# Rebased drain counters for the PSUM banks, and a new handshake for reuse of the output staging buffer

A Trainium2 kernel in raw Bass, reviewed for correctness before it was run.

## The reference

~~~python
import numpy as np
import jax
import jax.numpy as jnp
def _softmax(x, axis=-1):
    return jax.nn.softmax(x, axis=axis)
def _gelu(x):
    return jax.nn.gelu(x, approximate=True)
def _silu(x):
    return jax.nn.silu(x)
def _sigmoid(x):
    return jax.nn.sigmoid(x)
def _layernorm(x, axis=-1, eps=1e-05):
    m = jnp.mean(x, axis=axis, keepdims=True)
    v = jnp.var(x, axis=axis, keepdims=True)
    return (x - m) / jnp.sqrt(v + eps)
def _scatter_add(tgt, idx, src, axis=0):
    return tgt.at[idx].add(src)
def _segment_sum(src, seg, n):
    return jax.ops.segment_sum(src, seg, n)
kernel_name = 'mk_decoder_postln_d1_seqx_r8_62f7e4'
def setup_inputs(seed: int=0):
    np.random.seed(seed)
    _w = jnp.asarray
    def _rec_inputs():
        import jax
        import jax.numpy as jnp
        _rk = jax.random.key(seed)
        x = -0.0005847 + 1 * jax.random.normal(jax.random.fold_in(_rk, 1), (32, 128, 128), jnp.float32)
        _lenS = 128 - jax.random.randint(jax.random.fold_in(_rk, 7), (32,), 0, max(1, 128 // 4) + 1, jnp.int32)
        _lenS2 = 128 - jax.random.randint(jax.random.fold_in(_rk, 8), (32,), 0, max(1, 128 // 4) + 1, jnp.int32)
        _ctx_1024P = jax.random.normal(jax.random.fold_in(_rk, 11), (32, 16, 128), jnp.float32)
        _ctx_1024c = jax.random.dirichlet(jax.random.fold_in(_rk, 511), 0.3 * jnp.ones((16,), jnp.float32), (32, 128))
        _ctx_1024t = jnp.einsum('bsk,bkd->bsd', _ctx_1024c, _ctx_1024P)
        _ctx_1024t = _ctx_1024t * jax.lax.rsqrt(jnp.mean(jnp.square(_ctx_1024t)) + 1e-12) * 0.953939
        ctx_1024 = 2.81802e-05 + 1.00001 * (_ctx_1024t + 0.3 * jax.random.normal(jax.random.fold_in(_rk, 611), (32, 128, 128), jnp.float32))
        _validS = jnp.arange(128)[None, :] < _lenS[:, None]
        _validS2 = jnp.arange(128)[None, :] < _lenS2[:, None]
        _causal = jnp.tril(jnp.ones((128, 128), dtype=bool))
        mask_BxS2_ik1 = jnp.where(jnp.broadcast_to(_validS2[:, :], (32, 128)), 1, 0).astype(jnp.int32)
        return (x, ctx_1024, mask_BxS2_ik1)
    x, ctx_1024, mask_BxS2_ik1 = _rec_inputs()
    def _L0_attn_setup():
        import jax, jax.numpy as jnp
        import numpy as np
        B, N, D = (4, 256, 128)
        H, HD = (8, 64)
        FF = 512
        ETA = 0.1
        DT = 0.01
        GAMMA_FLOOR = 0.1
        EPS = 1e-05
        def layernorm(x, g, b):
            m = jnp.mean(x, -1, keepdims=True)
            v = jnp.var(x, -1, keepdims=True)
            return (x - m) * jax.lax.rsqrt(v + EPS) * g + b
        def _cf_scan(d):
            dT = jnp.swapaxes(d, 0, 1)
            def step(c, di):
                a = di - 1.0 / c
                return (a, a)
            _, rest = jax.lax.scan(step, dT[0], dT[1:])
            return jnp.swapaxes(jnp.concatenate([dT[:1], rest], 0), 0, 1)
        def bk_core_diag(V, gamma):
            d = jax.lax.complex(V + 2.0, -gamma)
            a = _cf_scan(d)
            b = _cf_scan(d[:, ::-1])[:, ::-1]
            G = 1.0 / (a + b - d)
            return jnp.stack([G.real, G.imag], axis=-1)
        def hebbian_scan(q, k, v, gamma):
            qT = jnp.transpose(q, (1, 0, 2, 3))
            kT = jnp.transpose(k, (1, 0, 2, 3))
            vT = jnp.transpose(v, (1, 0, 2, 3))
            gT = jnp.swapaxes(gamma, 0, 1)
            W0 = jnp.zeros((q.shape[0], H, HD, HD), dtype=q.dtype)
            def step(W, inp):
                q_t, k_t, v_t, g_t = inp
                decay = jnp.exp(-g_t * DT)[:, None, None, None]
                W = decay * W + ETA * (k_t[..., :, None] * v_t[..., None, :])
                o = jnp.einsum('bhd,bhde->bhe', q_t, W)
                return (W, o)
            _, outs = jax.lax.scan(step, W0, (qT, kT, vT, gT))
            return jnp.transpose(outs, (1, 0, 2, 3)).reshape(q.shape[0], q.shape[1], H * HD)
        key = jax.random.key(seed)
        ks = jax.random.split(key, 12)
        s = lambda fan: 1.0 / np.sqrt(fan)
        return {'x': jax.random.normal(ks[0], (B, N, D), jnp.float32), 'ln1_g': jnp.ones((D,), jnp.float32), 'ln1_b': jnp.zeros((D,), jnp.float32), 'ln2_g': jnp.ones((D,), jnp.float32), 'ln2_b': jnp.zeros((D,), jnp.float32), 'ln3_g': jnp.ones((D,), jnp.float32), 'ln3_b': jnp.zeros((D,), jnp.float32), 'w_pot': jax.random.normal(ks[1], (D, 2), jnp.float32) * s(D), 'b_pot': jnp.zeros((2,), jnp.float32), 'w_bk': jax.random.normal(ks[2], (2, D), jnp.float32) * s(2), 'b_bk': jnp.zeros((D,), jnp.float32), 'w_qkv': jax.random.normal(ks[3], (D, 3 * H * HD), jnp.float32) * s(D), 'b_qkv': jnp.zeros((3 * H * HD,), jnp.float32), 'w_out': jax.random.normal(ks[4], (H * HD, D), jnp.float32) * s(H * HD), 'b_out': jnp.zeros((D,), jnp.float32), 'w_ff1': jax.random.normal(ks[5], (D, FF), jnp.float32) * s(D), 'b_ff1': jnp.zeros((FF,), jnp.float32), 'w_ff2': jax.random.normal(ks[6], (FF, D), jnp.float32) * s(FF), 'b_ff2': jnp.zeros((D,), jnp.float32)}
    _L0_attn_all = _L0_attn_setup()
    _L0_attn_in = {k: v for k, v in _L0_attn_all.items() if k in ('ln1_g', 'ln1_b', 'ln2_g', 'ln2_b', 'ln3_g', 'ln3_b', 'w_pot', 'b_pot', 'w_bk', 'b_bk', 'w_qkv', 'b_qkv', 'w_out', 'b_out', 'w_ff1', 'b_ff1', 'w_ff2', 'b_ff2')}
    del _L0_attn_all
    def _L0_xattn_setup():
        import jax, jax.numpy as jnp
        import numpy as np
        DIM = 128
        NUM_HEADS = 16
        HEAD_DIM = DIM // NUM_HEADS
        SCALE = HEAD_DIM ** (-0.5)
        def _split_heads(x):
            B, L, _ = x.shape
            return x.reshape(B, L, NUM_HEADS, HEAD_DIM).transpose(0, 2, 1, 3)
        key = jax.random.key(seed)
        ks = jax.random.split(key, 12)
        B, Q, S = (4, 900, 512)
        inp = {'query_vectors': jax.random.normal(ks[0], (B, Q, DIM), jnp.float32), 'key_input_flatten': jax.random.normal(ks[1], (B, S, DIM), jnp.float32), 'value_input_flatten': jax.random.normal(ks[2], (B, S, DIM), jnp.float32), 'attention_mask': jax.random.randint(ks[3], (B, S), 0, 2, jnp.int32), 'Wq': jax.random.normal(ks[4], (DIM, DIM), jnp.float32) * 0.02, 'bq': jnp.zeros((DIM,), jnp.float32), 'Wk': jax.random.normal(ks[5], (DIM, DIM), jnp.float32) * 0.02, 'bk': jnp.zeros((DIM,), jnp.float32), 'Wv': jax.random.normal(ks[6], (DIM, DIM), jnp.float32) * 0.02, 'bv': jnp.zeros((DIM,), jnp.float32), 'Wo': jax.random.normal(ks[7], (DIM, DIM), jnp.float32) * 0.02, 'bo': jnp.zeros((DIM,), jnp.float32)}
        return inp
    _L0_xattn_all = _L0_xattn_setup()
    _L0_xattn_in = {k: v for k, v in _L0_xattn_all.items() if k in ('Wq', 'bq', 'Wk', 'bk', 'Wv', 'bv', 'Wo', 'bo')}
    del _L0_xattn_all
    def _L0_ffn_setup():
        import jax, jax.numpy as jnp
        import numpy as np
        B, S, H, M, E, K = (4, 256, 128, 512, 8, 2)
        key = jax.random.key(seed)
        ks = jax.random.split(key, 6)
        x = jax.random.normal(ks[0], (B, S, H), dtype=jnp.float32)
        Wr = jax.random.normal(ks[1], (E, H), dtype=jnp.float32) * (1.0 / np.sqrt(H))
        W1 = jax.random.normal(ks[2], (E, M, H), dtype=jnp.float32) * np.sqrt(2.0 / (H + M))
        b1 = jax.random.normal(ks[3], (E, M), dtype=jnp.float32) * 1e-06
        W2 = jax.random.normal(ks[4], (E, H, M), dtype=jnp.float32) * np.sqrt(2.0 / (H + M))
        b2 = jax.random.normal(ks[5], (E, H), dtype=jnp.float32) * 1e-06
        return {'x': x, 'Wr': Wr, 'W1': W1, 'b1': b1, 'W2': W2, 'b2': b2}
    _L0_ffn_all = _L0_ffn_setup()
    _L0_ffn_in = {k: v for k, v in _L0_ffn_all.items() if k in ('Wr', 'W1', 'b1', 'W2', 'b2')}
    del _L0_ffn_all
    return {'x': x, 'ctx_1024': ctx_1024, 'mask_BxS2_ik1': mask_BxS2_ik1, 'L0_attn_ln1_g': _L0_attn_in['ln1_g'], 'L0_attn_ln1_b': _L0_attn_in['ln1_b'], 'L0_attn_ln2_g': _L0_attn_in['ln2_g'], 'L0_attn_ln2_b': _L0_attn_in['ln2_b'], 'L0_attn_ln3_g': _L0_attn_in['ln3_g'], 'L0_attn_ln3_b': _L0_attn_in['ln3_b'], 'L0_attn_w_pot': _L0_attn_in['w_pot'], 'L0_attn_b_pot': _L0_attn_in['b_pot'], 'L0_attn_w_bk': _L0_attn_in['w_bk'], 'L0_attn_b_bk': _L0_attn_in['b_bk'], 'L0_attn_w_qkv': _L0_attn_in['w_qkv'], 'L0_attn_b_qkv': _L0_attn_in['b_qkv'], 'L0_attn_w_out': _L0_attn_in['w_out'], 'L0_attn_b_out': _L0_attn_in['b_out'], 'L0_attn_w_ff1': _L0_attn_in['w_ff1'], 'L0_attn_b_ff1': _L0_attn_in['b_ff1'], 'L0_attn_w_ff2': _L0_attn_in['w_ff2'], 'L0_attn_b_ff2': _L0_attn_in['b_ff2'], 'L0_xattn_Wq': _L0_xattn_in['Wq'], 'L0_xattn_bq': _L0_xattn_in['bq'], 'L0_xattn_Wk': _L0_xattn_in['Wk'], 'L0_xattn_bk': _L0_xattn_in['bk'], 'L0_xattn_Wv': _L0_xattn_in['Wv'], 'L0_xattn_bv': _L0_xattn_in['bv'], 'L0_xattn_Wo': _L0_xattn_in['Wo'], 'L0_xattn_bo': _L0_xattn_in['bo'], 'L0_ffn_Wr': _L0_ffn_in['Wr'], 'L0_ffn_W1': _L0_ffn_in['W1'], 'L0_ffn_b1': _L0_ffn_in['b1'], 'L0_ffn_W2': _L0_ffn_in['W2'], 'L0_ffn_b2': _L0_ffn_in['b2']}
def reference(x, ctx_1024, mask_BxS2_ik1, L0_attn_ln1_g, L0_attn_ln1_b, L0_attn_ln2_g, L0_attn_ln2_b, L0_attn_ln3_g, L0_attn_ln3_b, L0_attn_w_pot, L0_attn_b_pot, L0_attn_w_bk, L0_attn_b_bk, L0_attn_w_qkv, L0_attn_b_qkv, L0_attn_w_out, L0_attn_b_out, L0_attn_w_ff1, L0_attn_b_ff1, L0_attn_w_ff2, L0_attn_b_ff2, L0_xattn_Wq, L0_xattn_bq, L0_xattn_Wk, L0_xattn_bk, L0_xattn_Wv, L0_xattn_bv, L0_xattn_Wo, L0_xattn_bo, L0_ffn_Wr, L0_ffn_W1, L0_ffn_b1, L0_ffn_W2, L0_ffn_b2):
    import jax
    import jax.numpy as jnp
    def _L0_attn_ref(x, ln1_g, ln1_b, ln2_g, ln2_b, ln3_g, ln3_b, w_pot, b_pot, w_bk, b_bk, w_qkv, b_qkv, w_out, b_out, w_ff1, b_ff1, w_ff2, b_ff2):
        import jax, jax.numpy as jnp
        import numpy as np
        B, N, D = (4, 256, 128)
        H, HD = (8, 64)
        FF = 512
        ETA = 0.1
        DT = 0.01
        GAMMA_FLOOR = 0.1
        EPS = 1e-05
        def layernorm(x, g, b):
            m = jnp.mean(x, -1, keepdims=True)
            v = jnp.var(x, -1, keepdims=True)
            return (x - m) * jax.lax.rsqrt(v + EPS) * g + b
        def _cf_scan(d):
            dT = jnp.swapaxes(d, 0, 1)
            def step(c, di):
                a = di - 1.0 / c
                return (a, a)
            _, rest = jax.lax.scan(step, dT[0], dT[1:])
            return jnp.swapaxes(jnp.concatenate([dT[:1], rest], 0), 0, 1)
        def bk_core_diag(V, gamma):
            d = jax.lax.complex(V + 2.0, -gamma)
            a = _cf_scan(d)
            b = _cf_scan(d[:, ::-1])[:, ::-1]
            G = 1.0 / (a + b - d)
            return jnp.stack([G.real, G.imag], axis=-1)
        def hebbian_scan(q, k, v, gamma):
            qT = jnp.transpose(q, (1, 0, 2, 3))
            kT = jnp.transpose(k, (1, 0, 2, 3))
            vT = jnp.transpose(v, (1, 0, 2, 3))
            gT = jnp.swapaxes(gamma, 0, 1)
            W0 = jnp.zeros((q.shape[0], H, HD, HD), dtype=q.dtype)
            def step(W, inp):
                q_t, k_t, v_t, g_t = inp
                decay = jnp.exp(-g_t * DT)[:, None, None, None]
                W = decay * W + ETA * (k_t[..., :, None] * v_t[..., None, :])
                o = jnp.einsum('bhd,bhde->bhe', q_t, W)
                return (W, o)
            _, outs = jax.lax.scan(step, W0, (qT, kT, vT, gT))
            return jnp.transpose(outs, (1, 0, 2, 3)).reshape(q.shape[0], q.shape[1], H * HD)
        b, n, d = x.shape
        xn1 = layernorm(x, ln1_g, ln1_b)
        pot = xn1 @ w_pot + b_pot
        V = pot[..., 0]
        gamma = jax.nn.softplus(pot[..., 1]) + GAMMA_FLOOR
        bk_features = bk_core_diag(V, gamma)
        x = x + bk_features @ w_bk + b_bk
        xn2 = layernorm(x, ln2_g, ln2_b)
        qkv = (xn2 @ w_qkv + b_qkv).reshape(b, n, 3, H, HD)
        q, k, v = (qkv[:, :, 0], qkv[:, :, 1], qkv[:, :, 2])
        heb = hebbian_scan(q, k, v, gamma)
        x = x + heb @ w_out + b_out
        xn3 = layernorm(x, ln3_g, ln3_b)
        x = x + jax.nn.gelu(xn3 @ w_ff1 + b_ff1) @ w_ff2 + b_ff2
        return x
    def _L0_xattn_ref(query_vectors, key_input_flatten, value_input_flatten, attention_mask, Wq, bq, Wk, bk, Wv, bv, Wo, bo):
        import jax, jax.numpy as jnp
        import numpy as np
        DIM = 128
        NUM_HEADS = 16
        HEAD_DIM = DIM // NUM_HEADS
        SCALE = HEAD_DIM ** (-0.5)
        def _split_heads(x):
            B, L, _ = x.shape
            return x.reshape(B, L, NUM_HEADS, HEAD_DIM).transpose(0, 2, 1, 3)
        B, Q, D = query_vectors.shape
        q = _split_heads(query_vectors @ Wq.T + bq) * SCALE
        k = _split_heads(key_input_flatten @ Wk.T + bk)
        v = _split_heads(value_input_flatten @ Wv.T + bv)
        scores = jnp.einsum('bhqd,bhsd->bhqs', q, k)
        scores = scores + attention_mask.astype(scores.dtype)[:, None, None, :] * -100.0
        probs = jax.nn.softmax(scores, axis=-1)
        ctx = jnp.einsum('bhqs,bhsd->bhqd', probs, v)
        ctx = ctx.transpose(0, 2, 1, 3).reshape(B, Q, D)
        return ctx @ Wo.T + bo
    def _L0_ffn_ref(x, Wr, W1, b1, W2, b2):
        import jax, jax.numpy as jnp
        import numpy as np
        B, S, H, M, E, K = (4, 256, 128, 512, 8, 2)
        logits = jnp.einsum('bsh,eh->bse', x, Wr)
        probs = jax.nn.softmax(logits, axis=-1)
        top_v, top_i = jax.lax.top_k(probs, K)
        top_v = top_v / jnp.sum(top_v, axis=-1, keepdims=True)
        out = jnp.zeros_like(x)
        for e in range(E):
            w_e = jnp.sum(jnp.where(top_i == e, top_v, 0.0), axis=-1)
            h = jnp.einsum('bsh,mh->bsm', x, W1[e]) + b1[e]
            h = jax.nn.gelu(h, approximate=False)
            y = jnp.einsum('bsm,hm->bsh', h, W2[e]) + b2[e]
            out = out + y * w_e[..., None]
        return out
    x = _layernorm(x + _L0_attn_ref(x, L0_attn_ln1_g, L0_attn_ln1_b, L0_attn_ln2_g, L0_attn_ln2_b, L0_attn_ln3_g, L0_attn_ln3_b, L0_attn_w_pot, L0_attn_b_pot, L0_attn_w_bk, L0_attn_b_bk, L0_attn_w_qkv, L0_attn_b_qkv, L0_attn_w_out, L0_attn_b_out, L0_attn_w_ff1, L0_attn_b_ff1, L0_attn_w_ff2, L0_attn_b_ff2), axis=-1)
    x = _layernorm(x + _L0_xattn_ref(x, ctx_1024, ctx_1024, mask_BxS2_ik1, L0_xattn_Wq, L0_xattn_bq, L0_xattn_Wk, L0_xattn_bk, L0_xattn_Wv, L0_xattn_bv, L0_xattn_Wo, L0_xattn_bo), axis=-1)
    x = _layernorm(x + _L0_ffn_ref(x, L0_ffn_Wr, L0_ffn_W1, L0_ffn_b1, L0_ffn_W2, L0_ffn_b2), axis=-1)
    return x
_drawn_inputs = setup_inputs
def setup_inputs(seed=0):
    import zlib
    import numpy as np
    out = dict(_drawn_inputs(seed))
    spreads = {'L0_attn_ln1_g': (1.0, 0.2),
     'L0_attn_ln1_b': (0.0, 0.1),
     'L0_attn_ln2_g': (1.0, 0.2),
     'L0_attn_ln2_b': (0.0, 0.1),
     'L0_attn_ln3_g': (1.0, 0.2),
     'L0_attn_ln3_b': (0.0, 0.268),
     'L0_attn_b_pot': (0.0, 0.1),
     'L0_attn_b_bk': (0.0, 0.1),
     'L0_attn_b_qkv': (0.0, 0.1),
     'L0_attn_b_out': (0.0, 0.1),
     'L0_attn_b_ff1': (0.0, 0.27),
     'L0_attn_b_ff2': (0.0, 0.1),
     'L0_xattn_bq': (0.0, 0.8),
     'L0_xattn_bk': (0.0, 2.0),
     'L0_xattn_bv': (0.0, 0.1),
     'L0_xattn_bo': (0.0, 0.1)}
    factors = {'L0_xattn_Wq': 7.667, 'L0_xattn_Wk': 7.659, 'L0_ffn_b1': 64.0, 'L0_ffn_b2': 64.0}
    for name, (base, spread) in spreads.items():
        noise = np.random.default_rng([zlib.crc32(name.encode()), seed]).standard_normal(out[name].shape)
        drawn = base * np.exp(spread * noise) if base else spread * noise
        out[name] = jnp.asarray(drawn.astype(out[name].dtype))
    for name, factor in factors.items():
        out[name] = (out[name] * factor).astype(out[name].dtype)
    return out
~~~

## The kernel before

This version passed the check below.

Parts that the change does not touch are left out, as marked.

~~~python
from contextlib import ExitStack
import numpy as np
import concourse.bass as bass
from concourse import mybir
F32 = mybir.dt.float32
BF16 = mybir.dt.bfloat16
I32 = mybir.dt.int32
ALU = mybir.AluOpType
ACT = mybir.ActivationFunctionType
AX = mybir.AxisListType
P = 128
SEQS = 32
T = 4
G = SEQS // T
GT = T * P
HEADS, HD = 8, 64
PAIRS = HEADS // 2
XH, XD = 16, 8
XC = XH // 4
FF = 512
FC = FF // P
EXP = 8
ETA, DT, GAMMA_FLOOR, EPS = 0.1, 0.01, 0.1, 1e-5
XSCALE = XD ** -0.5
MASKED = -100.0
CL = 8
CN = P // CL
FAR = 1.0e5
JOBS = (
# ... lines 30 to 46 left out
NB = 8
BANK = {name: n % NB for n, name in enumerate(JOBS)}
NTH = {name: n // NB for n, name in enumerate(JOBS)}
PER_GROUP = [sum(1 for b in BANK.values() if b == n) for n in range(NB)]
def bass_decoder(nc, A):
    ctx = ExitStack()
    with ctx:
        def sb(name, shape, dt=F32):
            return ctx.enter_context(nc.sbuf_tensor(name, shape, dt))
        def sem(name):
            return ctx.enter_context(nc.semaphore(name))
        bank = [ctx.enter_context(nc.psum_tensor(f"bank{n}", [P, 512], F32)) for n in range(NB)]
# ... lines 59 to 120 left out
        Y = sb("Y", [2 * SEQS, CL + 2, 2, 2, CN])
# ... lines 122 to 124 left out
        C = sb("C", [2 * SEQS, CN, 2, 2, 4])
        Cs = sb("Cs", [2 * SEQS, CN, 16])
        cmax, crec = sb("cmax", [2 * SEQS, CN]), sb("crec", [2 * SEQS, CN])
        S = sb("S", [2 * SEQS, CN + 1, 4])
# ... lines 129 to 131 left out
        Z = sb("Z", [2 * SEQS, CL + 1, 4, CN])
# ... lines 133 to 151 left out
        xn = sb("xn", [P, T, P])
        xnT = sb("xnT", [P, GT])
        stats = sb("stats", [P, T, 6])
        mv = sb("mv", [P, T, 2])
        vare = sb("vare", [P, T])
        rstd = sb("rstd", [P, T])
        qT, kT = sb("qT", [P, PAIRS, GT]), sb("kT", [P, PAIRS, GT])
        cumg = sb("cumg", [P, T, P])
        decay = sb("decay", [P, T, P])
        mix = sb("mix", [P, 2, 4 * XC * P])
        pT = [mix[:, n, :].rearrange("p (i c n) -> p i c n", i=4, c=XC) for n in range(2)]
        v_sb = mix[:, 0, :].rearrange("p (t n) -> p t n", t=T)
        at = [mix[:, 1, n * GT * 2:(n + 1) * GT * 2].rearrange("p (r a n) -> p r a n", r=2, a=PAIRS)
              for n in range(2)]
        hebT = [sb(f"hebT{n}", [P, PAIRS, P]) for n in range(2)]
        hT = [sb(f"hT{n}", [P, FC, GT]) for n in range(2)]
        ctxT = sb("ctxT", [P, GT])
        xa, xab = sb("xa", [P, T, P]), sb("xab", [P, T, P])
        qp, kp = qT, kT
        qp_b, kp_b = sb("qp_b", [P, XC, GT], BF16), sb("kp_b", [P, XC, GT], BF16)
        qm = [sb(f"qm{n}", [P, XC, P]) for n in range(2)]
        cT = [sb(f"cT{n}", [P, XC, P]) for n in range(2)]
        rsum = sb("rsum", [P, T, XH])
        cx = sb("cx", [P, T, XH, XD])
        cxT = sb("cxT", [P, GT])
        xb = sb("xb", [P, T, P])
        top8 = sb("top8", [P, T, 8])
        lg = sb("lg", [P, T, EXP])
        keep = sb("keep", [P, T, EXP])
        lsh = sb("lsh", [P, T, EXP])
        lex = sb("lex", [P, T, EXP])
        wraw = sb("wraw", [P, T, EXP])
        wsum, wrec = sb("wsum", [P, T]), sb("wrec", [P, T])
        gate = sb("gate", [P, T, EXP])
        gateT = sb("gateT", [EXP, GT])
        acc = sb("acc", [P, T, P])
        out_sb = sb("out_sb", [P, T, P])
        full = [sem(f"bank{n}_full") for n in range(NB)]
        free = [sem(f"bank{n}_drained") for n in range(NB)]
        pre_loaded = sem("pre_loaded")
        x_loaded = [sem(f"x_loaded{q}") for q in range(4)]
        weights_loaded = sem("weights_loaded")
        ctx_loaded = sem("ctx_loaded")
        zseq_loaded = sem("zseq_loaded")
        mask_loaded, maskb_ready = sem("mask_loaded"), sem("maskb_ready")
        out_stored = sem("out_stored")
        pool_const = sem("pool_const")
        wpotg_ready, wpotc_ready = sem("wpotg_ready"), sem("wpotc_ready")
        wmean_mm, potbias_mm, potbias_ready = sem("wmean_mm"), sem("potbias_mm"), sem("potbias_ready")
        lnb_ready = sem("lnb_ready")
        zrow_mm, zrow_copied = sem("zrow_mm"), sem("zrow_copied")
        bn1_ready, mv1_ready, vare1_ready, rstd1_ready = (
            sem("bn1_ready"), sem("mv1_ready"), sem("vare1_ready"), sem("rstd1_ready"))
        zpos_mm, zlink = sem("zpos_mm"), sem("zlink")
        z_ready, zln_ready, gamma_ready = sem("z_ready"), sem("zln_ready"), sem("gamma_ready")
        abs_done, exp_done = sem("abs_done"), sem("exp_done")
        drow_mm, scan_link, frac_ready, den_mm, green_ready = (
            sem("drow_mm"), sem("scan_link"), sem("frac_ready"), sem("den_mm"), sem("green_ready"))
        folded = sem("folded")
        bias_mm, bias_ready = sem("bias_mm"), sem("bias_ready")
        xbk_ready = sem("xbk_ready")
        x1_part = sem("x1_part")
        cumg_ready = sem("cumg_ready")
        sum_ready = sem("sum_ready")
        bn_ready = sem("bn_ready")
        mv_ready = sem("mv_ready")
        vare_ready = sem("vare_ready")
        rstd_ready = sem("rstd_ready")
        xn_ready = sem("xn_ready")
        x1b_ready, xf_ready, xsum_ready, xab_ready = (
            sem("x1b_ready"), sem("xf_ready"), sem("xsum_ready"), sem("xab_ready"))
        qpb_ready, kpb_ready = sem("qpb_ready"), sem("kpb_ready")
        negmax_ready = sem("negmax_ready")
        rsum_ready = sem("rsum_ready")
        lsh_ready, lex_ready, gate_link, gate_ready = (
            sem("lsh_ready"), sem("lex_ready"), sem("gate_link"), sem("gate_ready"))
        dve_held, pool_held = sem("dve_held"), sem("pool_held")
        LN2, LN3, LNA, LNB, LNC = range(5)
        NLN = 5 * T
        def take(pe, g, name):
            b = BANK[name]
            pe.wait_ge(free[b], g * PER_GROUP[b] + NTH[name])
            return bank[b]
        def filled(eng, g, name):
            b = BANK[name]
            eng.wait_ge(full[b], g * PER_GROUP[b] + NTH[name] + 1)
            return bank[b]
        def drained(eng, g, name):
            b = BANK[name]
            eng.wait_ge(free[b], g * PER_GROUP[b] + NTH[name] + 1)
        block = ctx.enter_context(nc.Block())
        PRE_LOADS = [
            (xT_all[:, :], A["xT"]), (w_pot[:, :], A["w_pot"]), (b_pot[:, :], A["b_pot"]),
            (ln1_g[:, :], A["ln1_g"]), (ln1_b[:, :], A["ln1_b"]), (ident[:, :], A["ident"]),
            (antid[:, :], A["antid"]), (fold_id[:, :], A["fold_id"]),
        ]
        LOADS = [
            (tri[:, :], A["tri"]), (after[:, :], A["after"]), (future[:, :], A["future"]),
            (pos_only[:, :], A["pos_only"]),
            (ln2_g[:, :], A["ln2_g"]), (ln2_b[:, :], A["ln2_b"]),
            (ln3_g[:, :], A["ln3_g"]), (ln3_b[:, :], A["ln3_b"]),
            (w_bk_bc[:, 0, :], A["w_bk"][0:1, :].broadcast_to([P, P])),
            (w_bk_bc[:, 1, :], A["w_bk"][1:2, :].broadcast_to([P, P])),
            (b_bk_bc[:, :], A["b_bk"].broadcast_to([P, P])),
            (w_qkv[:, :], A["w_qkv"]), (b_qk[:, :], A["b_qk"]), (b_v_row[:, :], A["b_v"]),
            (w_out[:, :, :], A["w_out"]), (b_out_bc[:, :], A["b_out"].broadcast_to([P, P])),
            (w_ff1[:, :], A["w_ff1"]), (b_ff1[:, :], A["b_ff1"]), (w_ff2[:, :, :], A["w_ff2"]),
            (b_ff2_bc[:, :], A["b_ff2"].broadcast_to([P, P])),
            (wq_pad[:, :, :], A["wq_pad"]), (wk_pad[:, :, :], A["wk_pad"]),
            (bq_pad[:, :], A["bq_pad"]), (bk_pad[:, :], A["bk_pad"]),
            (q_ones[:, :], A["q_ones"]), (k_ones[:, :], A["k_ones"]),
            (wv_t[:, :], A["wv_t"]), (wo_t[:, :], A["wo_t"]), (bv_col[:, :], A["bv"]),
            (bo_row[:, :], A["bo"]), (wr_t[:, :], A["wr_t"]), (w1_t[:, :, :], A["w1_t"]),
            (b1_c[:, :, :], A["b1"]), (w2_t[:, :, :, :], A["w2_t"]), (b2_r[:, :], A["b2"]),
        ]
        @block.sync
        def _(sp):
            for dst, src in PRE_LOADS:
                sp.dma_start(dst, src).then_inc(pre_loaded, 16)
            for q in range(4):
                sp.dma_start(x_all[:, 8 * q:8 * q + 8, :],
                             A["x"][:, 8 * q:8 * q + 8, :]).then_inc(x_loaded[q], 16)
            sp.wait_ge(zrow_copied, G)
            for n in range(2):
                sp.dma_start(zpot_seq[SEQS * n:SEQS * n + SEQS, :],
                             zpot_row[n:n + 1, :].rearrange("a (s p) -> a s p", p=P)
                             ).then_inc(zseq_loaded, 16)
            sp.wait_ge(green_ready, 1)
            sp.dma_start(ctxT[:, :], A["ctxT"][:, 0:GT]).then_inc(ctx_loaded, 16)
            sp.dma_start(mask_i[:, :], A["mask"][:, 0:GT]).then_inc(mask_loaded, 16)
            with sp.Fori(0, G - 1) as g:
                filled(sp, g, "cv")
                sp.dma_start(ctxT[:, :], A["ctxT"][:, bass.ds(g * GT + GT, GT)]).then_inc(ctx_loaded, 16)
                sp.dma_start(mask_i[:, :], A["mask"][:, bass.ds(g * GT + GT, GT)]).then_inc(mask_loaded, 16)
                sp.wait_ge(xn_ready, g * NLN + NLN)
                sp.dma_start(A["out"][:, bass.ds(g * T, T), :], out_sb[:, :, :]).then_inc(out_stored, 16)
            sp.wait_ge(xn_ready, G * NLN)
            sp.dma_start(A["out"][:, SEQS - T:SEQS, :], out_sb[:, :, :]).then_inc(out_stored, 16)
            sp.wait_ge(out_stored, 16 * G)
        @block.scalar
        def _(act):
            for dst, src in LOADS:
                act.dma_start(dst, src).then_inc(weights_loaded, 16)
            for n in range(G):
                act.wait_ge(zrow_mm, n + 1)
                nc.scalar.activation(zpot_row[:, n * GT:(n + 1) * GT], bank[n % 2][0:2, :],
                                     ACT.Copy).then_inc(zrow_copied, 1)
            act.wait_ge(z_ready, 1)
            nc.scalar.activation(zabs[:, :], zpot[:, 1, :], ACT.Abs).then_inc(abs_done, 1)
            act.wait_ge(abs_done, 1)
            nc.scalar.activation(zln[:, :], zabs[:, :], ACT.Exp, scale=-1.0).then_inc(exp_done, 1)
            act.wait_ge(exp_done, 1)
            nc.scalar.activation(zabs[:, :], zln[:, :], ACT.Ln, bias=1.0).then_inc(zln_ready, 1)
            act.wait_ge(bias_ready, 4)
            act.wait_ge(folded, 9)
            with act.Fori(0, G) as g:
                def drain(name, dst, func=ACT.Copy, bias=None, scale=1.0, src=None):
                    b = filled(act, g, name)
                    src_ap = b[:, :] if src is None else src(b)
                    kw = {} if bias is None else {"bias": bias}
                    nc.scalar.activation(dst, src_ap, func, scale=scale, **kw).then_inc(
                        free[BANK[name]], 1)
                drain("xh2T", xnT[:, :])
                drain("decay", decay[:, :, :].rearrange("p t n -> p (t n)"), ACT.Exp, scale=-DT)
                for p in range(PAIRS):
                    drain(f"q{p}", qT[:, p, :], ACT.Identity, bias=bg_qk[:, p:p + 1])
                for t in range(T):
                    drain(f"hpv{t}", hebT[t % 2][:, :, :].rearrange("p a n -> p (a n)"))
                drain("cv", vpad[:, :, :, 0:XD].rearrange("p t h d -> p (t h) d"),
                      src=lambda b: b[:, :].rearrange("p (n d) -> p n d", d=XD))
                drain("xh3T", xnT[:, :])
                for c in range(FC):
                    drain(f"ff1c{c}", hT[0][:, c, :], ACT.Gelu_apprx_tanh, bias=bg_ff1[:, c:c + 1])
                drain("xaT", xnT[:, :])
                for c in range(XC):
                    drain(f"qp{c}", qp[:, c, :], ACT.Identity, bias=bq_pad[:, c:c + 1])
                for t in range(T):
                    for i in range(4):
                        drain(f"st{t}i{i}", pT[t % 2][:, i, :, :].rearrange("p c n -> p (c n)"), ACT.Exp)
                    drain(f"xpv{t}", cT[t % 2][:, :, :].rearrange("p c n -> p (c n)"))
                drain("cxT", cxT[:, :])
                drain("xbT", xnT[:, :])
                act.wait_ge(lsh_ready, g + 1)
# ... lines 335 to 340 left out
        def _(pool):
# ... lines 342 to 366 left out
            with pool.Fori(0, G) as g:
                def ln_scale(stage, t):
                    n = stage * T + t
                    pool.wait_ge(mv_ready, g * NLN + n + 1)
                    pool.sem_inc(pool_held, 1)
                    nc.gpsimd.tensor_scalar(vare[:, t:t + 1], mv[:, t, 1:2], EPS, None, ALU.add
                                            ).then_inc(vare_ready, 1)
# ... lines 374 to 376 left out
                pool.wait_ge(mask_loaded, g * 16 + 16)
                pool.sem_inc(pool_held, 1)
                nc.gpsimd.tensor_copy(mask_b[:, :], mask_i[:, :]).then_inc(maskb_ready, 1)
                nc.gpsimd.tensor_tensor(
# ... lines 381 to 395 left out
                for c in range(XC):
                    drained(pool, g, f"kp{c}")
                    pool.sem_inc(pool_held, 1)
                    nc.gpsimd.tensor_copy(kp_b[:, c, :], kp[:, c, :]).then_inc(kpb_ready, 1)
                pool.wait_ge(xf_ready, g + 1)
# ... lines 401 to 404 left out
                for c in range(XC):
                    drained(pool, g, f"qp{c}")
                    pool.sem_inc(pool_held, 1)
                    nc.gpsimd.tensor_copy(qp_b[:, c, :], qp[:, c, :]).then_inc(qpb_ready, 1)
                nc.gpsimd.tensor_tensor(
# ... lines 410 to 416 left out
        def _(dve):
# ... lines 418 to 510 left out
            def v3(buf):
                return buf[:, :].rearrange("p (c j) -> p c j", j=CL)
            link(nc.vector.tensor_tensor(v3(ra), pr0, pr0, ALU.mult))
            link(nc.vector.tensor_tensor(v3(rb), pi0, pi0, ALU.mult))
            link(nc.vector.tensor_tensor(rc[:, :], ra[:, :], rb[:, :], ALU.add))
            link(nc.vector.reciprocal(rd[:, :], rc[:, :]))
            for part, (p0, q0, p1, q1, op) in enumerate(((pr1, pr0, pi1, pi0, ALU.add),
                                                         (pi1, pr0, pr1, pi0, ALU.subtract))):
                link(nc.vector.tensor_tensor(v3(ra), p0, q0, ALU.mult))
                link(nc.vector.tensor_tensor(v3(rb), p1, q1, ALU.mult))
                link(nc.vector.tensor_tensor(rc[:, :], ra[:, :], rb[:, :], op))
                link(nc.vector.tensor_tensor(frac[0:SEQS, part, :], rc[0:SEQS, :], rd[0:SEQS, :], ALU.mult))
                link(nc.vector.tensor_tensor(frac[SEQS:rows, part, ::-1], rc[SEQS:rows, :], rd[SEQS:rows, :],
                                             ALU.mult))
            nc.vector.tensor_scalar(neg_id[:, :], ident[0:SEQS, 0:SEQS], -1.0, None, ALU.mult
                                    ).then_inc(frac_ready, 1)
            dve.wait_ge(den_mm, 1)
            link(nc.vector.tensor_copy(den[:, :, :].rearrange("p a s -> p (a s)"), bank[6][:, 0:2 * SEQS]))
            link(nc.vector.tensor_tensor(ga[:, :], den[:, 0, :], den[:, 0, :], ALU.mult))
            link(nc.vector.tensor_tensor(gb[:, :], den[:, 1, :], den[:, 1, :], ALU.mult))
            link(nc.vector.tensor_tensor(ga[:, :], ga[:, :], gb[:, :], ALU.add))
            link(nc.vector.reciprocal(gb[:, :], ga[:, :]))
            link(nc.vector.tensor_tensor(green[:, 0, :], den[:, 0, :], gb[:, :], ALU.mult))
            nc.vector.scalar_tensor_tensor(out=green[:, 1, :], in0=den[:, 1, :], scalar=-1.0,
                                           in1=gb[:, :], op0=ALU.mult, op1=ALU.mult).then_inc(green_ready, 1)
            dve.wait_ge(weights_loaded, 16 * len(LOADS))
            nc.vector.tensor_scalar(w_out[:, :, :], w_out[:, :, :], ETA, None, ALU.mult).then_inc(folded, 1)
            nc.vector.tensor_scalar(wq_pad[:, :, :], wq_pad[:, :, :], XSCALE, None, ALU.mult).then_inc(folded, 1)
            nc.vector.scalar_tensor_tensor(out=bq_pad[:, :], in0=bq_pad[:, :], scalar=XSCALE, in1=q_ones[:, :],
                                           op0=ALU.mult, op1=ALU.add).then_inc(folded, 1)
            nc.vector.tensor_tensor(bk_pad[:, :], bk_pad[:, :], k_ones[:, :], ALU.add).then_inc(folded, 1)
            nc.vector.tensor_scalar(lnb_cols[:, 1, :], ones[:, :], ln2_b[:, 0:1], None, ALU.mult
                                    ).then_inc(lnb_ready, 1)
            nc.vector.tensor_scalar(lnb_cols[:, 2, :], ones[:, :], bv_col[:, 0:1], None, ALU.mult
                                    ).then_inc(lnb_ready, 1)
            dve.wait_ge(bias_mm, 1)
            nc.vector.tensor_tensor(bg_qk[:, :], bank[7][:, 0:2 * PAIRS], b_qk[:, :], ALU.add
                                    ).then_inc(bias_ready, 1)
            dve.wait_ge(bias_mm, 2)
            nc.vector.tensor_copy(bg_v[:, :], bank[2][:, :]).then_inc(bias_ready, 1)
            dve.wait_ge(bias_mm, 3)
            nc.vector.tensor_tensor(bg_ff1[:, :], bank[3][:, 0:FC], b_ff1[:, :], ALU.add).then_inc(bias_ready, 1)
            dve.wait_ge(bias_mm, 4)
            nc.vector.tensor_copy(bo_bc[:, :], bank[4][:, 0:P]).then_inc(bias_ready, 1)
            nc.vector.tensor_scalar(w_qkv[:, :], w_qkv[:, :], ln2_g[:, 0:1], None, ALU.mult).then_inc(folded, 1)
            nc.vector.tensor_scalar(w_ff1[:, :], w_ff1[:, :], ln3_g[:, 0:1], None, ALU.mult).then_inc(folded, 1)
            with dve.Fori(0, G) as g:
                def ln_stats(stage, t, src):
                    n = stage * T + t
                    dve.wait_ge(sum_ready, g * NLN + n + 1)
                    nc.vector.bn_stats(stats[:, t, :], src).then_inc(bn_ready, 1)
                    dve.wait_ge(bn_ready, g * NLN + n + 1)
                    dve.sem_inc(dve_held, 1)
                    nc.vector.bn_aggr(mv[:, t, :], stats[:, t, :]).then_inc(mv_ready, 1)
                def ln_apply(stage, t, src, dst):
                    dve.wait_ge(rstd_ready, g * NLN + stage * T + t + 1)
                    nc.vector.tensor_scalar(dst, src, mv[:, t, 0:1], rstd[:, t:t + 1], ALU.subtract,
                                            ALU.mult).then_inc(xn_ready, 1)
                dve.wait_ge(xbk_ready, g + 1)
                for t in range(T):
                    nc.vector.scalar_tensor_tensor(
                        out=x1[:, t, :], in0=w_bk_bc[:, 0, :], scalar=green[:, 0, bass.ds(g * T + t, 1)],
                        in1=xbk[:, t, :], op0=ALU.mult, op1=ALU.add).then_inc(x1_part, 1)
                for t in range(T):
                    dve.wait_ge(x1_part, g * T + t + 1)
                    nc.vector.scalar_tensor_tensor(
                        out=x1[:, t, :], in0=w_bk_bc[:, 1, :], scalar=green[:, 1, bass.ds(g * T + t, 1)],
                        in1=x1[:, t, :], op0=ALU.mult, op1=ALU.add).then_inc(sum_ready, 1)
                    ln_stats(LN2, t, x1[:, t, :])
                for t in range(T):
                    ln_apply(LN2, t, x1[:, t, :], xn[:, t, :])
                for p in range(PAIRS):
                    b = filled(dve, g, f"k{p}")
                    nc.vector.tensor_scalar(kT[:, p, :], b[:, :], bg_qk[:, PAIRS + p:PAIRS + p + 1], None,
                                            ALU.add).then_inc(free[BANK[f"k{p}"]], 1)
                def values(t):
                    b = filled(dve, g, f"v{t}")
                    nc.vector.tensor_tensor(v_sb[:, t, :], b[:, :], bg_v[:, :], ALU.add
                                            ).then_inc(free[BANK[f"v{t}"]], 1)
                def decayed(t):
                    if t == 0:
                        drained(dve, g, "decay")
                    for r in range(2):
                        b = filled(dve, g, f"at{t}r{r}")
                        nc.vector.tensor_tensor(
                            at[t % 2][:, r, :, :], b[:, :].rearrange("p (a n) -> p a n", a=PAIRS),
                            decay[:, t, :].unsqueeze(1).broadcast_to([P, PAIRS, P]), ALU.mult
                        ).then_inc(free[BANK[f"at{t}r{r}"]], 1)
                def heb_sum(t):
                    if t == 0:
                        dve.wait_ge(x1b_ready, g + 1)
                    b = filled(dve, g, f"wo{t}")
                    nc.vector.tensor_tensor(x2[:, t, :], b[:, 0:P], x1b[:, t, :], ALU.add
                                            ).then_inc(free[BANK[f"wo{t}"]], 1)
                    drained(dve, g, f"wo{t}")
                    dve.sem_inc(sum_ready, 1)
                    ln_stats(LN3, t, x2[:, t, :])
                values(0)
# ... lines 609 to 623 left out
                for c in range(XC):
                    b = filled(dve, g, f"kp{c}")
                    nc.vector.tensor_scalar(kp[:, c, :], b[:, :], bk_pad[:, c:c + 1], None, ALU.add
                                            ).then_inc(free[BANK[f"kp{c}"]], 1)
                def residual(stage, name, t, dst, other):
                    b = filled(dve, g, name)
                    nc.vector.tensor_tensor(dst, b[:, 0:P], other, ALU.add).then_inc(free[BANK[name]], 1)
                    drained(dve, g, name)
                    dve.sem_inc(sum_ready, 1)
                    ln_stats(stage, t, dst)
                dve.wait_ge(xsum_ready, g + 1)
# ... lines 635 to 638 left out
                def maxima(t):
                    for i in range(4):
                        b = filled(dve, g, f"mx{t}i{i}")
                        nc.vector.tensor_reduce(
                            negmax[t % 2][:, i, 16:16 + XC], b[:, :].rearrange("p (c n) -> p c n", c=XC),
                            AX.X, ALU.max, negate=True).then_inc(free[BANK[f"mx{t}i{i}"]], 1)
                    b = filled(dve, g, f"mT{t}")
                    nc.vector.tensor_tensor(
                        qm[t % 2][:, :, :], b[:, 0:P].unsqueeze(1).broadcast_to([P, XC, P]),
                        qp[:, :, t * P:(t + 1) * P], ALU.add).then_inc(free[BANK[f"mT{t}"]], 1)
                def normalise(t):
                    b = filled(dve, g, f"ctT{t}")
# ... lines 651 to 653 left out
                    nc.vector.tensor_tensor(
                        cx[:, t, :, :], heads[:, :, 0:XD],
                        rsum[:, t, :].unsqueeze(2).broadcast_to([P, XH, XD]), ALU.mult
                    ).then_inc(free[BANK[f"ctT{t}"]], 1)
                maxima(0)
                for t in range(T):
# ... lines 660 to 664 left out
                    residual(LNB, f"xo{t}", t, x2[:, t, :], xab[:, t, :])
                for t in range(T):
                    ln_apply(LNB, t, x2[:, t, :], xb[:, t, :])
                b = filled(dve, g, "rl")
                nc.vector.tensor_copy(lg[:, :, :].rearrange("p t e -> p (t e)"), b[:, 0:T * EXP]
                                      ).then_inc(free[BANK["rl"]], 1)
                drained(dve, g, "rl")
                dve.sem_inc(dve_held, 1)
                for t in range(T):
                    nc.vector.max(top8[:, t, :], lg[:, t, :]).then_inc(gate_link, 1)
                dve.wait_ge(gate_link, g * 8 + 4)
                nc.vector.tensor_tensor(lsh[:, :, :], lg[:, :, :], top8[:, :, 0:1].broadcast_to([P, T, EXP]),
                                        ALU.subtract).then_inc(lsh_ready, 1)
                nc.vector.tensor_tensor(keep[:, :, :], lg[:, :, :], top8[:, :, 1:2].broadcast_to([P, T, EXP]),
                                        ALU.is_ge).then_inc(gate_link, 1)
                dve.wait_ge(gate_link, g * 8 + 5)
                dve.wait_ge(lex_ready, g + 1)
                nc.vector.tensor_tensor(wraw[:, :, :], lex[:, :, :], keep[:, :, :], ALU.mult
                                        ).then_inc(gate_link, 1)
                dve.wait_ge(gate_link, g * 8 + 6)
                nc.vector.tensor_reduce(wsum[:, :], wraw[:, :, :], AX.X, ALU.add).then_inc(gate_link, 1)
                dve.wait_ge(gate_link, g * 8 + 7)
                nc.vector.reciprocal(wrec[:, :], wsum[:, :]).then_inc(gate_link, 1)
                dve.wait_ge(gate_link, g * 8 + 8)
                nc.vector.tensor_tensor(gate[:, :, :], wraw[:, :, :],
                                        wrec[:, :].unsqueeze(2).broadcast_to([P, T, EXP]), ALU.mult
                                        ).then_inc(gate_ready, 1)
                dve.wait_ge(gate_ready, g + 1)
                b = filled(dve, g, "by")
                nc.vector.tensor_tensor(acc[:, :, :].rearrange("p t n -> p (t n)"), b[:, :],
                                        xb[:, :, :].rearrange("p t n -> p (t n)"), ALU.add
                                        ).then_inc(free[BANK["by"]], 1)
                drained(dve, g, "by")
                for e in range(EXP):
                    b = filled(dve, g, f"y{e}")
                    if e:
                        drained(dve, g, f"y{e - 1}")
                    for t in range(T):
                        ins = nc.vector.scalar_tensor_tensor(
                            out=acc[:, t, :], in0=b[:, t * P:(t + 1) * P], scalar=gate[:, t, e:e + 1],
                            in1=acc[:, t, :], op0=ALU.mult, op1=ALU.add)
                    ins.then_inc(free[BANK[f"y{e}"]], 1)
                drained(dve, g, f"y{EXP - 1}")
                for t in range(T):
                    dve.sem_inc(sum_ready, 1)
                    ln_stats(LNC, t, acc[:, t, :])
                dve.wait_ge(out_stored, g * 16)
                for t in range(T):
                    ln_apply(LNC, t, acc[:, t, :], out_sb[:, t, :])
        @block.tensor
        def _(pe):
            mm = nc.tensor.matmul
            pe.wait_ge(pre_loaded, 16 * len(PRE_LOADS))
            pe.wait_ge(pool_const, 12)
            pe.wait_ge(wpotg_ready, 1)
            mm(bank[2][:, 0:2], mean_w[:, :], w_potg[:, :], start=True, stop=True).then_inc(wmean_mm, 1)
            pe.wait_ge(lnb_ready, 1)
            mm(bank[3][:, 0:2], lnb_cols[:, 0, :], w_pot[:, :], start=True, stop=False)
            mm(bank[3][:, 0:2], ones[0:1, :], b_pot[:, :], start=False, stop=True).then_inc(potbias_mm, 1)
            pe.wait_ge(wpotc_ready, 1)
            for n in range(G):
                if n >= 2:
                    pe.wait_ge(zrow_copied, n - 1)
                mm(bank[n % 2][0:2, :], w_potc[:, :], xT_all[:, n * GT:(n + 1) * GT], start=True,
                   stop=True).then_inc(zrow_mm, 1)
            pe.wait_ge(zseq_loaded, 32)
            nc.tensor.transpose(bank[4][:, 0:2 * SEQS], zpot_seq[:, :], ident[0:2 * SEQS, 0:2 * SEQS]
                                ).then_inc(zpos_mm, 1)
            pe.wait_ge(zlink, 4)
            for part in range(2):
                for way, perm in enumerate((ident, antid)):
                    last = mm(bank[5][SEQS * way:SEQS * way + SEQS, P * part:P * part + P],
                              diag[:, part, :], perm[:, :], start=True, stop=True)
            last.then_inc(drow_mm, 1)
            pe.wait_ge(frac_ready, 1)
            for part in range(2):
                o = bank[6][:, SEQS * part:SEQS * part + SEQS]
                mm(o, frac[0:2 * SEQS, part, :], fold_id[:, :], start=True, stop=False)
                last = mm(o, d_row[0:SEQS, part, :], neg_id[:, :], start=False, stop=True)
            last.then_inc(den_mm, 1)
            pe.wait_ge(weights_loaded, 16 * len(LOADS))
            for j in range(2 * PAIRS):
                last = mm(bank[7][:, j:j + 1], w_qkv[:, j * P:(j + 1) * P], ln2_b[:, :], start=True, stop=True)
            last.then_inc(bias_mm, 1)
            pe.wait_ge(lnb_ready, 3)
            mm(bank[2][:, :], lnb_cols[:, 1, :], w_qkv[:, 2 * FF:3 * FF], start=True, stop=False)
            mm(bank[2][:, :], ones[0:1, :], b_v_row[:, :], start=False, stop=True).then_inc(bias_mm, 1)
            for j in range(FC):
                last = mm(bank[3][:, j:j + 1], w_ff1[:, j * P:(j + 1) * P], ln3_b[:, :], start=True, stop=True)
            last.then_inc(bias_mm, 1)
            mm(bank[4][:, 0:P], lnb_cols[:, 2, :], wo_t[:, :], start=True, stop=False)
            mm(bank[4][:, 0:P], ones[0:1, :], bo_row[:, :], start=False, stop=True).then_inc(bias_mm, 1)
            pe.wait_ge(bias_ready, 4)
            pe.wait_ge(folded, 9)
            with pe.Fori(0, G) as g:
                def done(ins, name):
                    ins.then_inc(full[BANK[name]], 1)
                def turn(name, stage, src):
                    for t in range(T):
                        pe.wait_ge(xn_ready, g * NLN + stage * T + t + 1)
                        if t == 0:
                            b = take(pe, g, name)
                        ins = nc.tensor.transpose(b[:, t * P:(t + 1) * P], src[:, t, :], ident[:, :])
                    done(ins, name)
                def wide(name, lhsT, rhs):
                    b = take(pe, g, name)
                    done(mm(b[:, :], lhsT, rhs, start=True, stop=True), name)
                turn("xh2T", LN2, xn)
                pe.wait_ge(cumg_ready, g + 1)
                b = take(pe, g, "decay")
                mm(b[:, :], after[:, :], cumg[:, :, :].rearrange("p t n -> p (t n)"), start=True, stop=True)
                for t in range(T):
                    ins = mm(b[:, t * P:(t + 1) * P], ident_b[:, :], future_b[:, :], start=False,
                             stop=True, skip_group_check=True)
                done(ins, "decay")
                drained(pe, g, "xh2T")
                for p in range(PAIRS):
                    wide(f"q{p}", w_qkv[:, p * P:(p + 1) * P], xnT[:, :])
                    wide(f"k{p}", w_qkv[:, FF + p * P:FF + (p + 1) * P], xnT[:, :])
                def tile(t):
                    return slice(t * P, (t + 1) * P)
                def values(t):
                    wide(f"v{t}", xnT[:, tile(t)], w_qkv[:, 2 * FF:3 * FF])
                def scores(t):
                    if t == 0:
                        for p in range(PAIRS):
                            drained(pe, g, f"q{p}")
                            drained(pe, g, f"k{p}")
                    for r in range(2):
                        b = take(pe, g, f"at{t}r{r}")
                        rows = slice(HD * r, HD * r + HD)
                        for p in range(PAIRS):
                            ins = mm(b[:, tile(p)], kT[rows, p, tile(t)], qT[rows, p, tile(t)],
                                     start=True, stop=True)
                        done(ins, f"at{t}r{r}")
                def weigh(t):
                    drained(pe, g, f"v{t}")
                    b = take(pe, g, f"hpv{t}")
                    for r in range(2):
                        drained(pe, g, f"at{t}r{r}")
                        for p in range(PAIRS):
# ... lines 806 to 948 left out
def host_layout(inp):
# ... lines 950 to 965 left out
    return {
# ... lines 967 to 977 left out
        "fold_id": c(np.tile(np.eye(SEQS, dtype=np.float32), (2, 1))),
# ... lines 979 to 998 left out
def kernel(**inputs):
# ... lines 1000 to 1003 left out
    A = {k[3:]: nc.dram_tensor(k, v.shape, mybir.dt.from_np(v.dtype), kind="ExternalInput").ap()
         for k, v in arrays.items()}
    A["out"] = nc.dram_tensor("out", (P, SEQS, P), F32, kind="ExternalOutput").ap()
# ... lines 1007 to 1010 left out
~~~

## The change

The change makes every "buffer is free" wait in the group loop need a real increment, including on the first trip, where several such waits used to compare against zero. The tensor engine primes each bank's drain semaphore with one count before its loop, and `take` and `drained` each ask for one more. The output staging tile gets its own counter `out_free`, primed once by the vector engine. The sync engine raises it after each in-loop store has landed, so the vector engine no longer waits on the DMA's semaphore directly.

~~~diff
--- before.py
+++ after.py
@@ -194,8 +194,9 @@
         ctx_loaded = sem("ctx_loaded")
         zseq_loaded = sem("zseq_loaded")
         mask_loaded, maskb_ready = sem("mask_loaded"), sem("maskb_ready")
         out_stored = sem("out_stored")
+        out_free = sem("out_free")
         pool_const = sem("pool_const")
         wpotg_ready, wpotc_ready = sem("wpotg_ready"), sem("wpotc_ready")
         wmean_mm, potbias_mm, potbias_ready = sem("wmean_mm"), sem("potbias_mm"), sem("potbias_ready")
         lnb_ready = sem("lnb_ready")
@@ -229,17 +230,17 @@
         LN2, LN3, LNA, LNB, LNC = range(5)
         NLN = 5 * T
         def take(pe, g, name):
             b = BANK[name]
-            pe.wait_ge(free[b], g * PER_GROUP[b] + NTH[name])
+            pe.wait_ge(free[b], g * PER_GROUP[b] + NTH[name] + 1)
             return bank[b]
         def filled(eng, g, name):
             b = BANK[name]
             eng.wait_ge(full[b], g * PER_GROUP[b] + NTH[name] + 1)
             return bank[b]
         def drained(eng, g, name):
             b = BANK[name]
-            eng.wait_ge(free[b], g * PER_GROUP[b] + NTH[name] + 1)
+            eng.wait_ge(free[b], g * PER_GROUP[b] + NTH[name] + 2)
         block = ctx.enter_context(nc.Block())
         PRE_LOADS = [
             (xT_all[:, :], A["xT"]), (w_pot[:, :], A["w_pot"]), (b_pot[:, :], A["b_pot"]),
             (ln1_g[:, :], A["ln1_g"]), (ln1_b[:, :], A["ln1_b"]), (ident[:, :], A["ident"]),
@@ -284,8 +285,10 @@
                 sp.dma_start(ctxT[:, :], A["ctxT"][:, bass.ds(g * GT + GT, GT)]).then_inc(ctx_loaded, 16)
                 sp.dma_start(mask_i[:, :], A["mask"][:, bass.ds(g * GT + GT, GT)]).then_inc(mask_loaded, 16)
                 sp.wait_ge(xn_ready, g * NLN + NLN)
                 sp.dma_start(A["out"][:, bass.ds(g * T, T), :], out_sb[:, :, :]).then_inc(out_stored, 16)
+                sp.wait_ge(out_stored, g * 16 + 16)
+                sp.sem_inc(out_free, 1)
             sp.wait_ge(xn_ready, G * NLN)
             sp.dma_start(A["out"][:, SEQS - T:SEQS, :], out_sb[:, :, :]).then_inc(out_stored, 16)
             sp.wait_ge(out_stored, 16 * G)
         @block.scalar
@@ -553,8 +556,9 @@
             dve.wait_ge(bias_mm, 4)
             nc.vector.tensor_copy(bo_bc[:, :], bank[4][:, 0:P]).then_inc(bias_ready, 1)
             nc.vector.tensor_scalar(w_qkv[:, :], w_qkv[:, :], ln2_g[:, 0:1], None, ALU.mult).then_inc(folded, 1)
             nc.vector.tensor_scalar(w_ff1[:, :], w_ff1[:, :], ln3_g[:, 0:1], None, ALU.mult).then_inc(folded, 1)
+            dve.sem_inc(out_free, 1)
             with dve.Fori(0, G) as g:
                 def ln_stats(stage, t, src):
                     n = stage * T + t
                     dve.wait_ge(sum_ready, g * NLN + n + 1)
@@ -707,9 +711,9 @@
                 drained(dve, g, f"y{EXP - 1}")
                 for t in range(T):
                     dve.sem_inc(sum_ready, 1)
                     ln_stats(LNC, t, acc[:, t, :])
-                dve.wait_ge(out_stored, g * 16)
+                dve.wait_ge(out_free, g + 1)
                 for t in range(T):
                     ln_apply(LNC, t, acc[:, t, :], out_sb[:, t, :])
         @block.tensor
         def _(pe):
@@ -755,8 +759,10 @@
             mm(bank[4][:, 0:P], lnb_cols[:, 2, :], wo_t[:, :], start=True, stop=False)
             mm(bank[4][:, 0:P], ones[0:1, :], bo_row[:, :], start=False, stop=True).then_inc(bias_mm, 1)
             pe.wait_ge(bias_ready, 4)
             pe.wait_ge(folded, 9)
+            for b in range(NB):
+                pe.sem_inc(free[b], 1)
             with pe.Fori(0, G) as g:
                 def done(ins, name):
                     ins.then_inc(full[BANK[name]], 1)
                 def turn(name, stage, src):
~~~

## The check

The check is the build for the chip, then a run in the instruction-level simulator with its race detector on. The run must end, and the outputs must be finite and agree with the reference within bounds. The ways it can end:

A. it passes
B. a data race: two accesses to the same memory (SBUF, PSUM or DRAM) that nothing orders, a PSUM bank conflict among them
C. a semaphore race: a wait that different increments can meet, or an increment or clear that is not ordered with a wait and can change what the wait sees
D. deadlock or hang: instructions wait on each other for ever, whether the build finds the cycle, the simulator stops, or the run times out
E. NaN or inf turns up in an output or on the way
F. wrong values: finite, but they differ from the reference by more than the check allows
G. a read of memory that was never written or still holds another tile's data, or an access out of bounds
H. the build refuses the kernel: no space, an operand or instruction that the hardware rules do not allow, or a check of the builder such as low-precision accumulation
I. the chip stops the program with an error

## The review, before the run

**Bank drain counters, `free[b]`.** This is the widest edit.
- The incrementers are now PE, once per bank with `pe.sem_inc(free[b], 1)`, and ACT or DVE, once per job with `.then_inc(free[BANK[name]], 1)`.
- Let PG be `PER_GROUP[b]`. The total is 1 + 8·PG.
- The largest `take` value is 7·PG + (PG−1) + 1 = 8·PG. The largest `drained` value is 8·PG + 1. Both are reachable, and the second is exactly the total.
- First trip, first job in a bank: `take` needs 1, which the priming gives. `drained` needs 2, so the job's own drain must have happened. For job n, `take` needs n + 1, which is the priming plus n earlier drains. Old and new thresholds are equivalent at every index.
- `filled` uses `full[b]`, which gets no priming, and its value is rightly unchanged.

**Can another increment stand in for the priming?** A drain on ACT or DVE follows `filled`. That follows a PE matmul's `full` increment, which follows `pe.sem_inc` in PE program order. Later drains in a bank are serialised by `take`. The order of increments on each `free[b]` is therefore fixed, and no wait can be met by a different set.

**Priming and the banks' earlier users.** The primes stand after `pe.wait_ge(bias_ready, 4)` and `pe.wait_ge(folded, 9)`. Setup reads of banks 2, 3, 4 and 7 raise `bias_ready`. The `den` copy from bank 6 precedes the folds through `link`. Banks 0 and 1 feed the `zrow_copied` chain. The first `take` was vacuous before (≥ 0), so bank ordering at loop entry is the same. The prime carries no data dependency, so a sequencer-side increment is enough.

**Output staging, `out_sb` and `out_free`.**
- DVE gives 1 before its loop. SP gives one per trip of `Fori(0, G - 1)`, which is 7. The total is 8.
- DVE waits `out_free >= g + 1` for g = 0..7, so its largest wait is 8. Counts match.
- SP's increment for trip g follows `sp.wait_ge(out_stored, g * 16 + 16)`, so store g has fully landed. DVE's overwrite in trip g+1 needs g + 2 counts, which includes that increment. The write-after-read is ordered through SP.
- SP's first increment needs `xn_ready` at 20, which needs DVE's LNC writes of trip 0. Those follow DVE's own priming, so the two incrementers are ordered.
- The last store, after the loop, needs no `out_free` count. It ends on `out_stored` = 128 = 16·8.

**Deadlock.** SP now blocks for its own store before the next trip. The store depends on no later engine step. The `ctxT` and `mask_i` loads for group g+1 are issued before that block in trip g, so the group has its inputs. DVE at the end of trip g+1 waits only for store g. No cycle appears.

**Input prefetch buffers.** `ctxT` and `mask_i` are still overwritten only after `filled(sp, g, "cv")`. The added wait only delays SP and removes no ordering.

**Resources and build.** One semaphore is added to roughly eighty, and the Trainium skill's overview gives 256 per core. Wait values remain the affine form g·k + c. The constants shift by one, so register demand barely moves. `sem_inc` already appears on DVE and Pool; PE and SP are new users of the same engine method. The loop variable `b` in the PE body does not leak into `wide` or `turn`, which bind their own.

**Numerics, shapes, uninitialised reads.** No compute instruction, operand, layout or dtype changes. Priming lets no engine read a bank earlier, because reads are gated by `full`.

**Least trusted place.** The elided parts of the PE, DVE and Pool bodies deserve the least trust. A raw `wait_ge(free[...])` there that bypassed `take` and `drained` would now be one count too weak. Every visible use goes through the helpers, and the visible raw uses of `free` are increments only, which need no rebasing.

Chances: A 88%, B 3%, C 3%, D 3%, E 0.5%, F 0.5%, G 0.5%, H 1%, I 0.5%.

Forecast: A

## The result

The version passed the check.

## Which parts matter

Each of these was run through the same check:

- the change without its part at lines 233 to 233 (from `pe.wait_ge(free[b], g * PER_GROUP[b] + NTH[name])`) of the kernel before: failed with a data race ("PsumBankConflict: PSUM bank conflict (core 0): Activation READ(bank1) and the earlier PE WRITE(bank1) both use PSUM bank 1, partitions 0-31, and nothing orders them: the earlier instruction is PE instruction #53 and engine Activation is only synchronized with PE instructions through #45. Two engines may not access one 2048-byte PSUM bank within the same 32-partition quadrant at the same time, reads included and whether or not their bytes overlap (here partitions 0-127 on PE and 0-127 on Activation): the bank is one single-ported RAM per partition and the")
- the change without its part at lines 241 to 241 (from `eng.wait_ge(free[b], g * PER_GROUP[b] + NTH[name] + 1)`) of the kernel before: failed with a data race ("RaceCondition: Single-core race (core 0) / WRITE(xnT) without proper synchronization with prior op READ(xnT) which is PE instruction #51, but this WRITE is only synchronized with PE instructions through #40. / Prior Instruction I-1631 :  PE Matmult wait:S[bank7_drained]>=R[PE_tmp_1626] out=[dt.float32@bank7_set:[[512, 128], [1, 512]]] in=[dt.float32@xnT_set:[[512, 128], [1, 512]], dt.float32@w_qkv_set+768:[[1536, 128], [1, 128]]] start_tensor_calc=True stop_tensor_calc=True tile_size=(128, 128) tile_position=(0, 0)  update:S[bank7_full]++1")
- the change without its part at lines 711 to 759 (from `dve.wait_ge(out_stored, g * 16)`) of the kernel before: deadlocked ("DeadlockException: Deadlock detected! / simulate(): machine quiescent with 13 timeline(s) still parked — deadlock: /   core 0 I-1076: parked on SemWait { wait: SyncWait { sync_type: semaphore, id: 103, ant_name: Some("bank3_full"), wait_mode: sem_ge_reg, wait_value: None, wait_reg: Some("DVE_tmp_1073") }, receive_overhead_ns: 7 }")

## Why

**The evidence in short.** The changed kernel passed, and three runs with a part left out failed. Those runs show that the prime and both raised thresholds depend on each other.

**What `free[b]` counts.** PE adds one to each bank's semaphore with `pe.sem_inc(free[b], 1)`. Every job then adds one through its ACT or DVE reader. For the job with `NTH` = n in trip g, `take` needs `g * PER_GROUP[b] + NTH[name] + 1`. That is the prime plus all earlier drains of the bank. `drained` needs one more, which is the job's own drain. `full[b]` has no prime, so `filled` rightly keeps its value.

**Numbering the PE instructions.** Counting only matmuls and transposes, from 1, PE issues 36 before its loop: 1 + 2 + 8 + 1 + 4 + 4 + 8 + 2 + 4 + 2. In trip 0:
- the `xh2T` transposes are #37 to #40;
- the `decay` matmuls are #41 to #45;
- q0, k0, q1, k1, q2, k2, q3, k3 are #46 to #53.

The tool prints #51 reading `w_qkv_set+768`. That offset is FF + 2·P, which is k2, so the count holds.

**`take` left at its old value.** PE's k3 (#53) wrote bank 1 while ACT was synchronised with PE only through #45, the last `decay` matmul. The prime alone met the wait, so nothing held k3 until ACT had drained `decay` from that bank. With the `+ 1`, the wait needs the prime and that drain. The Trainium skill's PSUM page says the hardware neither arbitrates nor stalls such a collision; it raises an error and can return wrong data.

**`drained` left at its old value.** `drained(pe, g, "xh2T")` became a wait for 1, which the prime meets. PE then read `xnT` in #46 to #51 with nothing ordering those reads against ACT's write of `xnT`. The message says that write was synchronised through #40, the last `xh2T` transpose, so it is the drain of `xh2T`. If q3 follows in bank 0, as the job order implies, its `take` needs that same drain, so PE could get no further than #51 before it.

**The prime left out.** This part also restored the old `out_stored` wait, so it is a joint test. In PE's code order, `turn("xh2T", …)` reaches `take` before the transposes that would raise `full`. ACT's first step in its loop is `drain("xh2T", …)`, whose `filled` comes before its increment of `free`. So PE waits for a count that has to come first from ACT's drain of `xh2T`, and ACT waits for a fill that PE gives after that wait. DVE parked on `bank3_full`, which fits `filled(dve, g, "k0")`, the first `filled` in its loop. The restored `out_stored` wait comes later in DVE's order and needs only 0 in trip 0, so it does not explain this deadlock.

**`out_sb`.** DVE primes `out_free` once, and SP adds one in each of 7 trips. DVE's largest wait is 8. Each SP increment follows `sp.wait_ge(out_stored, g * 16 + 16)`, so the store has finished before DVE's wait for g + 2 in the next trip is met.

Without DVE's prime, DVE would wait for 1 in trip 0. SP would wait for `xn_ready` of 20, which comes after that wait, so both would stop (not run). Without SP's new wait, the increment would follow only the issue of the store, and DVE could overwrite bytes still being read (not run).

**What is not settled.** No run isolates the `out_free` lines. The job list and several loop bodies are left out above, so bank numbers beyond those the messages confirm are inferred from `n % NB`.

## On a chip

No run on a chip is shown. By the Trainium skill's PSUM page, a sequencer-only increment does not signal that earlier engine work has completed; by the code, the primes need no such signal, and SP's increment stands behind a wait for the full DMA count. Whether the real engines and stores keep to the simulated ordering rests on nothing shown.

## The review in hindsight

The review was right. The step that decided it was working the thresholds out by index: "For job n, `take` needs n + 1, which is the priming plus n earlier drains", together with the check that `filled` uses an unprimed semaphore. The left-out runs bear out the thresholds and the prime: without either `+ 1` the prime stands in for a missing drain, and without the prime the kernel deadlocks, as the code says it must when the first `take` cannot pass. No run tests a changed `filled`.

It also asked whether another increment could stand in for the prime, and answered from PE's program order.

One small gap is real. Its list of the banks' setup users covers 0, 1, 2, 3, 4, 6 and 7 and leaves out bank 5, which PE writes for `d_row` before the loop. The conclusion does not suffer, because the first wait was already vacuous before the change. The review gave that reason itself.

It kept its doubt for raw waits on `free` in the lines left out, a fair reserve; the passing run showed no failure from such a wait.

## What to carry to other kernels

When a counting semaphore gets an initial credit, raise every wait on it by that credit: the wait for reuse and the wait for completion alike. The runs here show each half failing differently: a missed raise gives a race, because the credit poses as a drain, and a missing credit gives a deadlock. Check the first job and the first reuse of each buffer with real numbers, and leave counters without a credit alone.
